# A change to a kernel

A Trainium2 kernel in Tile. Each change is traced through the code before it is run; then its result is given, and at the end why.

## The inputs

The reference program's inputs, by name, type and shape:

~~~text
x: float32 [6250, 128]
src: int32 [206250]
dst: int32 [206250]
edge_type_9: int32 [206250]
L0_gnn_W: float32 [128, 128]
L0_gnn_b: float32 [128]
L1_gnn_W_msg: float32 [128, 128]
L1_gnn_b_msg: float32 [128]
L1_gnn_edge_embed: float32 [9, 128]
L1_gnn_W_ih: float32 [384, 128]
L1_gnn_W_hh: float32 [384, 128]
L1_gnn_b_ih: float32 [384]
L1_gnn_b_hh: float32 [384]
~~~

## The kernel

This version passes the check below. Parts that the changes do not touch are left out, as marked.

~~~python
import itertools
from contextlib import ExitStack
import concourse.bass as bass
import concourse.tile as tile
from concourse import mybir
from concourse.bass import ds
from concourse.masks import make_identity
from concourse._compat import with_exitstack
F32 = mybir.dt.float32
BF16 = mybir.dt.bfloat16
F32R = mybir.dt.float32r
I32 = mybir.dt.int32
I16 = mybir.dt.int16
AF = mybir.ActivationFunctionType
ALU = mybir.AluOpType
AX = mybir.AxisListType
PSUM = bass.MemoryType.PSUM
DRAM = bass.MemoryType.DRAM
P = 128
N = 6250
NB = 49
NP = NB * P
H = 128
TYPES = 9
E = 206250
GT = 16
NG = 101
NT = NG * GT
CB = 7
NCH = NB // CB
EPS = 1e-5
HALF = P // 2
WP = 125
WB = 25
ROWS = 3
GB = 4
NW = NP // 2
TW = 32
SPAN = 32
CODES = NB + 1
DC = 2 * P
FRONT = [(0, P)] + [(d, DC) for d in range(P, NP, DC)]
HP = 7
SPL = 3
LEVELS = 4
BY_ACT = (0, 2, 4, 6)
NARROW = 1
BACK = [(0, 3 * P)] + [(d, min(4 * P, NP - d)) for d in range(3 * P, NP, 4 * P)]
def spread(n, k):
    return [n * (i + 1) // k for i in range(k)]
def general(tc, bad_i, x, src, dst, etype, w0T, b0, wmsgT, b_msg, emb, wihT, whhT, b_ih, b_hh, out):
# ... lines 52 to 55 left out
    with tc.If(bad), ExitStack() as ctx:
        dram = ctx.enter_context(tc.tile_pool(name="g_dram", bufs=1, space=DRAM))
        one = ctx.enter_context(tc.tile_pool(name="g_one", bufs=1))
        psp = ctx.enter_context(tc.tile_pool(name="g_ps", bufs=1, space=PSUM))
        xg = dram.tile([NP, H], F32, name="xg")
        hg = dram.tile([NP, H], F32, name="hg")
        table = dram.tile([NP, H], F32, name="table_g")
        outg = dram.tile([NP, H], F32, name="outg")
        counts = dram.tile([NP, TYPES], F32, name="counts_g")
        ident = one.tile([P, P], F32, name="g_ident")
        make_identity(nc, ident)
        ones = one.tile([P, P], F32, name="g_ones")
        nc.vector.memset(ones, 1.0)
        eps = one.tile([P, 1], F32, name="g_eps")
        nc.vector.memset(eps, EPS)
        iota = one.tile([P, P], F32, name="g_iota")
        nc.gpsimd.iota(iota, pattern=[[1, P]], base=0, channel_multiplier=0,
                       allow_small_or_imprecise_dtypes=True)
        starts = one.tile([P, NB], F32, name="g_starts")
        nc.gpsimd.iota(starts, pattern=[[P, NB]], base=0, channel_multiplier=0,
                       allow_small_or_imprecise_dtypes=True)
        w0 = one.tile([P, H], F32, name="g_w0")
        wmsg = one.tile([P, H], F32, name="g_wmsg")
        wih = one.tile([P, 3 * H], F32, name="g_wih")
        whh = one.tile([P, 3 * H], F32, name="g_whh")
        rows_b = one.tile([1, 5 * H], F32, name="g_rows_b")
        bhh_row = one.tile([1, 2 * H], F32, name="g_bhh_row")
        emb_sb = one.tile([TYPES, H], F32, name="g_emb")
        bmsg_sb = one.tile([TYPES, H], F32, name="g_bmsg")
        for to, of in (
            (w0, w0T),
            (wmsg, wmsgT),
            (wih, wihT),
            (whh, whhT),
            (rows_b[:, : 3 * H], b_ih.unsqueeze(0)),
# ... lines 91 to 99 left out
        zero = one.tile([P, H], F32, name="g_zero")
# ... lines 101 to 103 left out
        deg = one.tile([P, NB], F32, name="g_deg")
        nc.vector.memset(deg, 0.0)
        low_i = one.tile([P, GT], I32, name="g_low_i")
        idx = one.tile([P, GT], I32, name="g_idx")
        to_i = one.tile([P, GT], I32, name="g_to_i")
        typ_i = one.tile([P, GT], I32, name="g_typ_i")
        val = one.tile([P, GT], F32, name="g_val")
        hot = one.tile([P, GT, P], F32, name="g_hot")
        hot_n = one.tile([P, GT, NB], F32, name="g_hot_n")
        def one_hot(to, values, n):
            nc.vector.tensor_tensor(
                to,
                values.unsqueeze(2).to_broadcast([P, GT, n]),
                iota[:, :n].unsqueeze(1).to_broadcast([P, GT, n]),
                ALU.is_equal,
            )
        with tc.For_i(0, NG) as g:
# ... lines 121 to 127 left out
            ps = psp.tile([P, NB], F32, name="g_deg_ps")
# ... lines 129 to 131 left out
        norm = one.tile([P, NB], F32, name="g_norm")
        nc.vector.tensor_scalar(norm, deg, 1.0, None, op0=ALU.max)
        nc.scalar.activation(norm, norm, AF.Sqrt)
        nc.vector.reciprocal(norm, norm)
        xb = one.tile([P, H], F32, name="g_xb")
        f = one.tile([P, H], F32, name="g_f")
        st = one.tile([P, 6], F32, name="g_st")
        mv = one.tile([P, 2], F32, name="g_mv")
        rstd = one.tile([P, 1], F32, name="g_rstd")
        def layernorm():
            nc.vector.bn_stats(st, xb)
            nc.vector.bn_aggr(mv, st)
            nc.scalar.activation(rstd, mv[:, 1:2], AF.Sqrt, bias=eps)
            nc.vector.reciprocal(rstd, rstd)
            nc.vector.tensor_scalar(f, xb, mv[:, 0:1], 0.0, op0=ALU.subtract, op1=ALU.max)
            nc.vector.tensor_scalar(f, f, rstd, None, op0=ALU.mult)
# ... lines 148 to 152 left out
        rows = one.tile([P, GT, H], F32, name="g_rows")
        acc = one.tile([P, P], F32, name="g_acc")
        tacc = one.tile([P, TYPES], F32, name="g_tacc")
        hot_t = one.tile([P, GT, TYPES], F32, name="g_hot_t")
        def sums_to(w, of, types):
# ... lines 158 to 160 left out
            with tc.For_i(0, NG) as g:
# ... lines 162 to 172 left out
                ps = psp.tile([P, P], F32, name="g_acc_ps")
# ... lines 174 to 176 left out
                if types:
# ... lines 178 to 180 left out
                    pt = psp.tile([P, TYPES], F32, name="g_typ_ps")
# ... lines 182 to 184 left out
        with tc.For_i(0, NB) as w:
# ... lines 186 to 188 left out
            ps = psp.tile([P, H], F32, name="g_l0_ps")
# ... lines 190 to 196 left out
        cnt = one.tile([P, TYPES], F32, name="g_cnt")
        cntT = one.tile([TYPES, P], F32, name="g_cntT")
        hT = one.tile([P, P], F32, name="g_hT")
        msg = one.tile([P, P], F32, name="g_msg")
        rz = one.tile([P, 2 * H], F32, name="g_rz")
        n = one.tile([P, H], F32, name="g_n")
        with tc.For_i(0, NB) as w:
# ... lines 204 to 207 left out
            pt = psp.tile([P, P], F32, name="g_turn")
            nc.tensor.transpose(pt[:TYPES, :], cnt, ident)
            nc.vector.tensor_copy(cntT, pt[:TYPES, :])
            pm = psp.tile([P, P], F32, name="g_msg_ps")
# ... lines 212 to 214 left out
            ph = psp.tile([P, P], F32, name="g_turn")
            nc.tensor.transpose(ph, f, ident)
            nc.vector.tensor_copy(hT, ph)
            pg = psp.tile([P, 4 * H], F32, name="g_gates")
# ... lines 219 to 251 left out
):
# ... lines 253 to 255 left out
    const = ctx.enter_context(tc.tile_pool(name="const", bufs=1))
    early = ctx.enter_context(ExitStack())
    dram = ctx.enter_context(tc.tile_pool(name="dram", bufs=1, space=DRAM))
    flat = dram.tile([NT + 1, 2 * 4 * HALF], I16, name="flat")
    types_d = dram.tile([SPL * TYPES, NP], BF16, name="types_d")
    adj_d = [dram.tile([P, NB, n], BF16, name=f"adj_d{c}") for c, (_, n) in enumerate(BACK)]
    ident = const.tile([P, P], F32, name="ident")
    make_identity(nc, ident)
    ident_b = const.tile([P, P], BF16, name="ident_b")
    nc.vector.tensor_copy(ident_b, ident)
    ones = const.tile([P, P], F32, name="ones")
    nc.vector.memset(ones, 1.0)
    eps = const.tile([P, 1], F32, name="eps")
    nc.vector.memset(eps, EPS)
    iota = const.tile([P, P + 1], BF16, name="iota")
    nc.gpsimd.iota(iota, pattern=[[1, P + 1]], base=0, channel_multiplier=0,
                   allow_small_or_imprecise_dtypes=True)
    iota_1 = const.tile([P, P], BF16, name="iota_1")
    nc.vector.tensor_copy(iota_1, iota[:, 1:])
    xs = const.tile([P, NB, H], F32, name="xs")
    rstd = const.tile([P, NB], F32, name="rstd")
    sh = const.tile([P, NB], F32, name="sh")
    b0_b = const.tile([P, H], F32, name="b0_b")
    w0_sb = const.tile([P, H], F32, name="w0_sb")
    bih = const.tile([P, 3], F32, name="bih")
    bhh = const.tile([P, 3], F32, name="bhh")
    brz = const.tile([P, 2], F32, name="brz")
    emb_s = const.tile([SPL * TYPES, H], BF16, name="emb_s")
    reach = const.tile([P, NB], F32, name="reach")
    leave = const.tile([P, NB, len(BACK)], F32, name="leave")
    once = early.enter_context(tc.tile_pool(name="once", bufs=1))
    lo_t = once.tile([P, NW, 2], BF16, name="lo_t")
    code_t = once.tile([P, NW, 2], BF16, name="code_t")
    for t in (lo_t, code_t):
        nc.vector.memset(t[:, WP * WB :, :], 0.0)
    hot = [early.enter_context(tc.tile_pool(name="hot_a", bufs=1))]
    turns = itertools.count()
    def one_hot(to, twice, of):
        n, m = to.shape[1:]
        nc.vector.tensor_tensor(
            to.rearrange("p j (k t) -> p j k t", t=2),
            twice.unsqueeze(2).to_broadcast([P, n, m // 2, 2]),
            of[:, :m].rearrange("p (k t) -> p k t", t=2).unsqueeze(1).to_broadcast([P, n, m // 2, 2]),
            ALU.is_equal,
        )
    def hots(w0, place=None):
        if place is None:
            pool = hot[next(turns) % 2]
            hot_l = pool.tile([P, TW, P], BF16, name="hot_l")
            hot_c = pool.tile([P, TW, CODES], BF16, name="hot_c")
        else:
            hot_l = place[:, : TW * P].rearrange("p (t n) -> p t n", n=P)
            hot_c = place[:, TW * P : TW * (P + CODES)].rearrange("p (t n) -> p t n", n=CODES)
        one_hot(hot_l, lo_t[:, w0 : w0 + TW, :], iota)
        one_hot(hot_c, code_t[:, w0 : w0 + TW, :], iota_1)
        return hot_l, hot_c
    def run(steps, n):
        for _ in range(n):
            if next(steps, "end") == "end":
                return
    work = early.enter_context(tc.tile_pool(name="work", bufs=2, reuse_waits="tile"))
    adj_odd = early.enter_context(tc.tile_pool(name="adj_odd", bufs=1, reuse_waits="tile"))
    first_place = adj_odd.tile([P, NB, DC], BF16, name="adj").rearrange("p n d -> p (n d)")
    adj_first = first_place[:, : NB * P].rearrange("p (n d) -> p n d", d=P)
    with tc.tile_pool(name="pro", bufs=1) as pro, tc.manual_schedule(engines={mybir.EngineType.DVE}):
        look = ExitStack()
        raw = look.enter_context(tc.tile_pool(name="raw", bufs=1, side="right"))
        pps = look.enter_context(tc.tile_pool(name="turn_ps", bufs=6, space=PSUM))
        dps = look.enter_context(tc.tile_pool(name="row_ps", bufs=1, space=PSUM))
        heads = pro.tile([NG, GT], I32, name="heads")
        dst_i = raw.tile([P, NT], I32, name="dst_i")
        src_i = raw.tile([P, NT], I32, name="src_i")
        typ_i = raw.tile([P, NT], I32, name="typ_i")
        nc.sync.dma_start(out=heads, in_=dst[0, :].rearrange("(g t) -> g t", t=GT))
        nc.sync.dma_start(out=dst_i, in_=dst)
        nc.scalar.dma_start(out=src_i, in_=src)
        nc.sync.dma_start(out=typ_i, in_=etype)
        nc.vector.memset(xs[:, full, :], 0.0)
        for c in range(NCH):
            lo, hi = c * CB, min((c + 1) * CB, full)
            nc.sync.dma_start(
                out=xs[:, lo:hi, :], in_=x[lo * P : hi * P, :].rearrange("(b p) f -> p b f", p=P)
            )
        nc.sync.dma_start(out=xs[:tail, full, :], in_=x[full * P : N, :])
        emb_bmsg = work.tile([P, DC // P, H], F32, name="y", bufs=1)
        emb_f, bmsg_f = emb_bmsg[:TYPES, 0, :], emb_bmsg[:TYPES, 1, :]
        starts = raw.tile([NG, P], F32, name="starts")
        nc.gpsimd.iota(starts, pattern=[[2 * WB, P]], base=0, channel_multiplier=0,
                       allow_small_or_imprecise_dtypes=True)
        nodes = pro.tile([P, WB], F32, name="nodes")
        nc.gpsimd.iota(nodes, pattern=[[2, WB]], base=0, channel_multiplier=2 * WB,
                       allow_small_or_imprecise_dtypes=True)
        one_b = pro.tile([P, 1], BF16, name="one_b")
        nc.vector.memset(one_b, 1.0)
        less = raw.tile([NG, GT, P], BF16, name="less")
# ... lines 351 to 356 left out
        base_ps = dps.tile([P, 1], F32, name="base_ps")
        for j in range(GT):
            nc.tensor.matmul(base_ps, less[:, j, :], one_b[:NG, :], start=(j == 0), stop=(j == GT - 1))
        base = pro.tile([P, 1], F32, name="base")
        nc.vector.tensor_scalar(base, base_ps, 1.0, float(NT - SPAN + 1), op0=ALU.max, op1=ALU.min)
        nc.vector.tensor_scalar(base, base, -1.0, None, op0=ALU.add)
        base_i = pro.tile([P, 2], I32, name="base_i")
        for h in range(2):
            nc.vector.tensor_scalar(base_i[:, h : h + 1], base, float(h * HALF * NT), None, op0=ALU.add)
        span = pro.tile([P, 2, SPAN], I32, name="span")
        for h in range(2):
            nc.gpsimd.indirect_dma_start(
                out=span[:, h, :],
                out_offset=None,
                in_=dst.rearrange("p t -> (p t)").unsqueeze(1),
                in_offset=bass.IndirectOffsetOnAxis(ap=base_i[:, h : h + 1], axis=0),
            )
        nc.vector.tensor_scalar(base, base, 2.0, -1.0, op0=ALU.mult, op1=ALU.add)
        dst_f = raw.tile([P, NT], F32, name="dst_f")
        nc.scalar.copy(dst_f, dst_i)
        low_i = raw.tile([P, NT], I32, name="low_i")
        nc.vector.tensor_scalar(low_i, src_i, P - 1, None, op0=ALU.bitwise_and)
        low_b = raw.tile([P, NT], BF16, name="low_b")
        nc.scalar.copy(low_b, low_i)
        nc.vector.tensor_scalar(src_i, src_i, 7, None, op0=ALU.logical_shift_right)
        code_b = raw.tile([P, NT], BF16, name="code_b")
        nc.vector.tensor_copy(code_b, src_i)
        typ_b = raw.tile([P, NT], BF16, name="typ_b")
        nc.vector.tensor_scalar(typ_b, typ_i, 0.0, float(TYPES - 1), op0=ALU.max, op1=ALU.min)
        row_i = pro.tile([P, WB], I32, name="row_i")
        nc.vector.memset(row_i, 0.0)
        pick = raw.tile([WB, 2 * WP - WB], F32, name="pick")
        nc.gpsimd.memset(pick, 0.0)
        nc.gpsimd.tensor_copy(pick[:, WP - WB : WP], ident[:WB, :WB])
        is_less = raw.tile([P, WB, 2 * SPAN], BF16, name="is_less")
        row = pro.tile([P, WB], F32, name="row")
        def search():
            nc.vector.tensor_tensor(
                is_less,
                span.rearrange("p h t -> p (h t)").unsqueeze(1).to_broadcast([P, WB, 2 * SPAN]),
                nodes.unsqueeze(2).to_broadcast([P, WB, 2 * SPAN]),
                ALU.is_lt,
            )
        def search_sums():
            nc.vector.tensor_reduce(row, is_less, AX.X, ALU.add)
            nc.vector.tensor_scalar(row, row, base, 0.0, op0=ALU.add, op1=ALU.max)
            nc.vector.tensor_scalar(row, row, float(4 * HALF), None, op0=ALU.mult)
        st = pro.tile([P, NB, 6], F32, name="st")
        stats_left = iter(range(NB))
        def stats(n):
            for b in itertools.islice(stats_left, n):
                nc.vector.bn_stats(st[:, b, :], xs[:, b, :])
        def last_of_search():
            split = WP // WB
            row_ps = dps.tile([P, P], F32, name="row_ps")
            nc.tensor.transpose(row_ps[:WB, :], row, ident)
            row_t = raw.tile([WB, P], F32, name="row_t")
            nc.vector.tensor_copy(row_t, row_ps[:WB, :])
            stats(11)
            row2_ps = dps.tile([P, P], F32, name="row_ps")
            for r in range(split):
                nc.tensor.matmul(
                    row2_ps[:WP, :WB],
                    pick[:, WP - WB - r * WB : 2 * WP - WB - r * WB],
                    row_t[:, r:WP:split],
                    start=(r == 0),
                    stop=(r == split - 1),
                )
            nc.vector.tensor_copy(row_i[:WP, :], row2_ps[:WP, :WB])
        turned = raw.tile([P, NT // P + 1, 2, 4, HALF], I16, name="turned")
        for k0 in range(0, NT // P + 1, 4):
            k1 = min(k0 + 4, NT // P + 1)
            n = min(P, NT - k0 * P)
            for i, given in enumerate((dst_f, code_b, typ_b, low_b)):
                ps = pps.tile([P, 4, P], F32, name="turn")
                for k in range(k0, k1):
                    n = min(P, NT - k * P)
                    cols = slice(k * P, k * P + n)
                    nc.tensor.matmul(
                        ps[:n, k - k0, :],
                        given[:, cols],
                        ident if given is dst_f else ident_b,
                        start=True,
                        stop=True,
                    )
                to = turned[:n, k0:k1, :, i, :]
                halves = ps[:n, : k1 - k0, :].rearrange("p k (h j) -> p k h j", h=2)
                if i in (1, 2):
                    nc.vector.tensor_scalar(to, halves, 1.0, None, op0=ALU.add)
                else:
                    nc.scalar.copy(to, halves)
            if k0 == 0:
                stats(8)
            if k0 == 4:
                search()
            if k0 == 8:
                search_sums()
            if n == P:
                nc.sync.dma_start(
                    out=flat[k0 * P : k1 * P, :].rearrange("(k p) e -> p k e", p=P),
                    in_=turned[:, k0:k1].rearrange("p k h f e -> p k (h f e)"),
                )
            else:
                nc.sync.dma_start(out=flat[k0 * P : NT, :], in_=turned[:n, k0].rearrange("p h f e -> p (h f e)"))
        last_of_search()
        far = raw.tile([1, 4 * P], I16, name="far")
        nc.gpsimd.memset(far, -2.0)
        nc.sync.dma_start(out=flat[NT : NT + 1, :], in_=far)
        look.close()
        tab1_p = early.enter_context(tc.tile_pool(name="tab1_p", bufs=1, side="right"))
        tab1 = [
            tab1_p.tile([P, SPL, CB, H], BF16, name=f"tab1_{q}")
            if q < NARROW
            else tab1_p.tile([P, 2, CB, H], F32R, name=f"tab1_{q}")
            for q in range(NCH)
        ]
        look = ExitStack()
        wnd = look.enter_context(tc.tile_pool(name="wnd", bufs=2))
        pps = look.enter_context(tc.tile_pool(name="turn_ps", bufs=5, space=PSUM))
        tps = look.enter_context(tc.tile_pool(name="sums_ps", bufs=2, space=PSUM))
        dps = look.enter_context(tc.tile_pool(name="deg_ps", bufs=1, space=PSUM))
# ... lines 478 to 484 left out
        mine = [pro.tile([P, WB * ROWS, 2], I16, name=f"mine{d}") for d in range(2)]
        for d in range(2):
            nc.gpsimd.iota(mine[d].rearrange("p (b r) t -> p b r t", r=ROWS),
                           pattern=[[2 * WP, WB], [0, ROWS], [0, 2]], base=d, channel_multiplier=2,
                           allow_small_or_imprecise_dtypes=True)
        rows3 = SPL * TYPES
        both = 32 + rows3
        first_level = TYPES - LEVELS
        levels = pro.tile([P, LEVELS], F32, name="levels")
        nc.gpsimd.iota(levels, pattern=[[-2, LEVELS]], base=-2 * first_level - 1, channel_multiplier=0,
                       allow_small_or_imprecise_dtypes=True)
        nc.gpsimd.tensor_scalar(levels, levels, 0.5, None, op0=ALU.mult)
        sel = pro.tile([P, TYPES, both], BF16, name="sel")
        nc.gpsimd.memset(sel, 0.0)
        top = pro.tile([1, both], BF16, name="top")
        nc.gpsimd.memset(top, 0.0)
        for d in range(2):
            half = slice(d * HALF, (d + 1) * HALF)
            for k in range(TYPES):
                at = 32 * d + k
                last = at + 2 * TYPES + 1
                nc.gpsimd.memset(sel[half, k, at:last:TYPES], 1.0 if k < first_level else 0.5)
                if k > first_level:
                    nc.gpsimd.memset(sel[half, k, at - 1 : last - 1 : TYPES], -0.5)
            nc.gpsimd.memset(top[:, 32 * d + TYPES - 1 : 32 * d + rows3 : TYPES], float(HALF // 2))
        ones_b = pro.tile([TYPES, GB * WP], BF16, name="ones_b")
        nc.gpsimd.memset(ones_b, 1.0)
        counts_p = look.enter_context(tc.tile_pool(name="counts_p", bufs=1, side="right"))
        counts = counts_p.tile([rows3, NW, 2], BF16, name="counts")
        nc.gpsimd.memset(counts[:, WP * WB :, :], 0.0)
        stats(NB)
        mean = once.tile([P, NB], F32, name="mean")
        apart = pro.tile([P, NB], F32, name="apart")
        dev = once.tile([P, NB], F32, name="dev")
        nc.vector.tensor_sub(apart, st[:, :, 1], st[:, :, 4])
        nc.vector.tensor_add(dev, st[:, :, 2], st[:, :, 5])
        nc.vector.tensor_mul(apart, apart, apart)
        nc.vector.scalar_tensor_tensor(dev, apart, float(H // 4), dev, op0=ALU.mult, op1=ALU.add)
        nc.vector.tensor_scalar(dev, dev, 1.0 / H, EPS, op0=ALU.mult, op1=ALU.add)
        nc.vector.tensor_add(mean, st[:, :, 1], st[:, :, 4])
        nc.vector.tensor_add(brz, bih[:, :2], bhh[:, :2])
        nc.vector.tensor_add(emb_f, emb_f, bmsg_f)
        terms = pro.tile([TYPES, SPL, H], BF16, name="terms")
# ... lines 528 to 533 left out
        groups = [(b, min(GB, WB - b)) for b in range(0, WB, GB)]
        typ_of = {}
        def fetch(b0_, nb):
            got = wnd.tile([P, GB, ROWS, 4, HALF], I16, name="got")
            for b in range(nb):
                nc.gpsimd.indirect_dma_start(
                    out=got[:, b].rearrange("p r f j -> p (r f j)"),
                    out_offset=None,
                    in_=edges_flat,
                    in_offset=bass.IndirectOffsetOnAxis(ap=row_i[:, b0_ + b : b0_ + b + 1], axis=0),
                )
            typ_of[b0_] = wnd.tile([P, GB * WP], BF16, name="typ")
            w0_ = b0_ * WP
            turns_ = {i: pps.tile([P, 4, P], F32, name="turn") for i in (1, 0, 2)}
            n = nb * ROWS
            g = got[:, :nb].rearrange("p b r f j -> p (b r) f j")
            inside = wnd.tile([P, 2, GB * ROWS, HALF], BF16, name="inside", bufs=1)
            fields = wnd.tile([P, GB * ROWS, 3, 2, HALF], BF16, name="fields")
            for d in range(2):
                nc.vector.tensor_tensor(
                    inside[:, d, :n].rearrange("p a (j t) -> p a j t", t=2),
                    g[:, :, 0, :].rearrange("p a (j t) -> p a j t", t=2),
                    mine[d][:, b0_ * ROWS : b0_ * ROWS + n].unsqueeze(2).to_broadcast([P, n, HALF // 2, 2]),
                    ALU.is_equal,
                )
            for d in range(2):
                nc.vector.tensor_tensor(
                    fields[:, :n, :, d, :],
                    g[:, :, 1:, :],
                    inside[:, d, :n].unsqueeze(2).to_broadcast([P, n, 3, HALF]),
                    ALU.mult,
                )
            for i in (1, 0, 2):
                for b in range(nb):
                    for r in range(ROWS):
                        nc.tensor.matmul(
                            turns_[i][:, b, :],
                            fields[:, b * ROWS + r, i].rearrange("p d j -> p (d j)"),
                            ident_b,
                            start=(r == 0),
                            stop=(r == ROWS - 1),
                        )
            for i in (1, 0, 2):
                ws = turns_[i][:, :nb, :WP]
                if i == 1:
                    nc.scalar.copy(typ_of[b0_][:, : nb * WP].rearrange("j (b p) -> j b p", p=WP), ws)
                else:
                    to = (code_t, None, lo_t)[i][:, w0_ : w0_ + nb * WP, :]
                    nc.scalar.copy(
                        to.rearrange("j (b p) t -> j b p t", p=WP), ws.unsqueeze(3).to_broadcast([P, nb, WP, 2])
                    )
        def count(b0_, nb):
            n = nb * WP
            typ = typ_of.pop(b0_)[:, :n]
            sums_t = tps.tile([P, 512], F32, name="sums")
            for k in range(TYPES):
                if k < first_level:
                    m = wnd.tile([P, GB * WP], BF16, name="m_dve", bufs=6)
                    nc.vector.tensor_scalar(m[:, :n], typ, float(1 + k), None, op0=ALU.is_equal)
                else:
                    m = wnd.tile([P, GB * WP], BF16, name="m_act", bufs=4)
                    nc.scalar.activation(m[:, :n], typ, AF.Sign, bias=levels[:, k - first_level : k - first_level + 1])
                nc.tensor.matmul(sums_t[:both, :n], sel[:, k, :], m[:, :n], start=(k == 0), stop=False)
            nc.tensor.matmul(sums_t[:both, :n], top, ones_b[:1, :n], start=False, stop=True)
            for d in (0, 1):
                nc.scalar.copy(counts[:, b0_ * WP : b0_ * WP + n, d], sums_t[32 * d : 32 * d + rows3, :n])
        def degrees(c):
            blocks = slice(c * CB, (c + 1) * CB)
            deg = dps.tile([P, CB], F32, name="deg")
            for k in range(CB):
                w = (c * CB + k) * P // 2
                nc.tensor.matmul(
                    deg[:, k : k + 1],
                    counts[:TYPES, w : w + P // 2, :].rearrange("t w d -> t (w d)"),
                    ones_b[:, :1],
                    start=True,
                    stop=True,
                )
            nc.vector.scalar_tensor_tensor(
                scale[:, blocks], deg, 1.0, dev[:, blocks], op0=ALU.max, op1=ALU.mult
            )
            nc.vector.tensor_copy(reach[:, blocks], deg)
            nc.scalar.activation(scale[:, blocks], scale[:, blocks], AF.Sqrt)
        scale = once.tile([P, NB], F32, name="scale")
        shift_ = once.tile([P, NB], F32, name="shift_")
        f_of = {}
        def rows_of(c):
            blocks = slice(c * CB, (c + 1) * CB)
            nc.vector.reciprocal(scale[:, blocks], scale[:, blocks])
            nc.vector.scalar_tensor_tensor(
                shift_[:, blocks], mean[:, blocks], -0.5, scale[:, blocks], op0=ALU.mult, op1=ALU.mult
            )
            if c < NCH - 2:
                f_of[c] = wnd.tile([P, CB, H], F32, name="f1", bufs=1)
            else:
                place = wnd.tile([P, GB * ROWS, 3, 2, HALF], BF16, name="fields")
                place = place.rearrange("p a f d j -> p (a f d j)")[:, : 2 * CB * H]
                f_of[c] = place.bitcast(F32).rearrange("p (b f) -> p b f", f=H)
            for k in range(CB):
                b = c * CB + k
                to, of, by, add = f_of[c][:, k, :], xs[:, b, :], scale[:, b : b + 1], shift_[:, b : b + 1]
                if c >= NCH - 3:
                    nc.scalar.activation(to, of, AF.Identity, bias=add, scale=by)
                else:
                    nc.vector.tensor_scalar(to, of, by, add, op0=ALU.mult, op1=ALU.add)
        def terms_of(c):
            f, tab = f_of.pop(c), tab1[c]
            nc.vector.tensor_scalar(tab[:, 0], f, 0.0, None, op0=ALU.max)
            if c < NARROW:
                nc.vector.scalar_tensor_tensor(f, f, 0.0, tab[:, 0], op0=ALU.max, op1=ALU.subtract)
                nc.vector.tensor_copy(tab[:, 1], f)
                nc.vector.tensor_tensor(tab[:, 2], f, tab[:, 1], ALU.subtract)
            else:
                nc.vector.scalar_tensor_tensor(
                    tab[:, 1], f, 0.0, tab[:, 0].bitcast(F32), op0=ALU.max, op1=ALU.subtract
                )
        for i in range(NCH):
            if i >= 3:
                degrees(i - 3)
            fetch(*groups[i])
            if i >= 1:
                count(*groups[i - 1])
            if i >= 3:
                rows_of(i - 3)
                terms_of(i - 3)
        degrees(NCH - 3)
        count(*groups[NCH - 1])
        rows_of(NCH - 3)
        degrees(NCH - 2)
        early_hots = [hots(0)]
        rows_of(NCH - 2)
        degrees(NCH - 1)
        early_hots.append(hots(TW, first_place[:, NB * P :]))
        rows_of(NCH - 1)
        for c in (NCH - 3, NCH - 2, NCH - 1):
            terms_of(c)
        nc.sync.dma_start(out=types_d, in_=counts.rearrange("p w d -> p (w d)"))
        look.close()
    accp = ctx.enter_context(tc.tile_pool(name="acc_ps", bufs=2, space=PSUM, reuse_waits="tile"))
    def sums(nd, tables, pieces_of):
        acc = accp.tile([P, 512], F32, name="acc")
        twice = nd == P
        def steps():
            for q, tab in enumerate(tables):
                a = pieces_of(q)
                for i in range(HP):
                    for s in range(tab.shape[1]):
                        nc.tensor.matmul(
                            acc[:, : 2 * P].rearrange("f (t n) -> f t n", t=2) if twice else acc[:, :nd],
                            tab[:, s, i, :],
                            a[:, i, :P].unsqueeze(1).to_broadcast([P, 2, P]) if twice else a[:, i, :nd],
                            start=(q == 0 and i == 0 and s == 0),
                            stop=(q == len(tables) - 1 and i == HP - 1 and s == tab.shape[1] - 1),
                        )
                        yield
        return acc, steps()
    hot.append(early.enter_context(tc.tile_pool(name="hot_b", bufs=1)))
    with tc.tile_pool(name="adj_even", bufs=1, reuse_waits="tile") as adj_even, tc.tile_pool(
        name="wide1", bufs=3, reuse_waits="tile"
    ) as wide1p, tc.tile_pool(
        name="ev_ps", bufs=3, space=PSUM, reuse_waits="tile"
    ) as evp, tc.manual_schedule(
        engines={mybir.EngineType.PE, mybir.EngineType.Activation, mybir.EngineType.DVE}
    ):
        def build(adj, batch, parts):
            hot_l, hot_c = batch
            made = []
            for part in parts:
                ps = evp.tile([P, 2, 512], F32, name="ev")
                for j in range(8):
                    t = part * 8 + j
                    for d in range(2):
                        half = slice(d * HALF, (d + 1) * HALF)
                        nc.tensor.matmul(
                            ps[:, d, j * NB : (j + 1) * NB],
# ... lines 709 to 712 left out
                        )
                made.append((part, ps))
            for part, ps in made:
                nc.scalar.copy(
# ... lines 717 to 719 left out
        def first_layer(c, acc):
# ... lines 721 to 723 left out
            r = work.tile([P, DC], F32, name="rl", bufs=1)
# ... lines 725 to 731 left out
            y = work.tile([P, DC // P, H], F32, name="y", bufs=1)
# ... lines 733 to 735 left out
            st = work.tile([P, DC // P, 6], F32, name="st2")
            mv = work.tile([P, DC // P, 2], F32, name="mv2", bufs=3)
# ... lines 738 to 746 left out
        RUN = 32
        cast_at = {0: (1, 2), 2: (3,), 3: (4,), 4: (5,), 5: (6,)}
        TOTAL = (NARROW * SPL + (NCH - NARROW) * 2) * HP
        ROUNDS = DC // RUN
# ... lines 751 to 754 left out
        before, late = None, iter(())
        NC = len(FRONT)
        for c in range(NC + 1):
# ... lines 758 to 766 left out
            if c < NC:
                adjs[c] = (adj_even if c % 2 else adj_odd).tile([P, NB, DC], BF16, name="adj") if c > 0 else adj_first
            rounds = nd // RUN if c < NC else ROUNDS
            ends = spread(TOTAL, rounds)
            def cast(q):
                wide[q] = wide1p.tile([P, HP, DC], F32R, name="wide1")
                make = nc.scalar.copy if (q - NARROW) % 2 == 0 else nc.vector.tensor_copy
                make(wide[q][:, :, :n], done[:, q * HP : (q + 1) * HP, :n])
# ... lines 775 to 809 left out
    early_p = tc.tile_pool(name="tab2a", bufs=1, reuse_waits="tile")
    with early_p as tab2a, tc.tile_pool(name="gru_a", bufs=2, reuse_waits="tile") as gru_a, tc.tile_pool(
        name="tab2b", bufs=1, reuse_waits="tile"
    ) as tab2b, tc.tile_pool(name="f2_p", bufs=2, reuse_waits="tile") as f2p, tc.tile_pool(
        name="back", bufs=4, reuse_waits="tile"
    ) as backp, tc.tile_pool(name="gru", bufs=2, reuse_waits="tile") as gru, tc.tile_pool(name="wide", bufs=3, side="right", reuse_waits="tile") as wide, tc.tile_pool(
        name="gate_ps", bufs=1, space=PSUM
    ) as gps:
        ident_r = gru_a.tile([P, P], F32R, name="ident_r", bufs=1)
        wmsg_sb = gru_a.tile([P, H], F32, name="wmsg_sb", bufs=1)
        wih_sb = gru_a.tile([P, 3 * H], F32, name="wih_sb", bufs=1)
        whh_sb = gru_a.tile([P, 3 * H], F32, name="whh_sb", bufs=1)
        tab2 = [
            (tab2a if c < NCH - 2 else tab2b).tile([P, 2, CB, H], F32R, name=f"tab2_{c}") for c in range(NCH)
        ]
        for c in range(NCH):
            f = f2p.tile([P, CB, H], F32, name="f2")
# ... lines 827 to 835 left out
        def second_layer(d0, nd, acc):
            nb = nd // P
            b0_ = d0 // P
            types = gru_a.tile([SPL * TYPES, 512], BF16, name="types")
            nc.sync.dma_start(out=types[:, :nd], in_=types_d[:, d0 : d0 + nd])
            sum_sb = gru_a.tile([P, 512], F32, name="sum_sb")
            nc.scalar.copy(sum_sb[:, :nd], acc[:, :nd])
            hT_ps = gps.tile([P, 512], F32, name="tr")
# ... lines 844 to 852 left out
            hT = gru_a.tile([P, 512], F32, name="hT")
            nc.vector.tensor_copy(hT[:, :nd], hT_ps[:, :nd])
            yield
            msg_ps = gps.tile([P, 512], F32, name="msg_ps")
            nc.tensor.matmul(msg_ps[:, :nd], wmsg_sb, sum_sb[:, :nd], start=True, stop=False)
            nc.tensor.matmul(msg_ps[:, :nd], emb_s, types[:, :nd], start=False, stop=True)
            msg = gru.tile([P, 512], F32, name="msg")
            nc.scalar.copy(msg[:, :nd], msg_ps[:, :nd])
            yield
            gates = [gps.tile([P, 512], F32, name=f"gate{g}") for g in range(4)]
# ... lines 863 to 870 left out
            r = gru.tile([P, 512], F32, name="rg")
            z = gru.tile([P, 512], F32, name="zg")
            nc.scalar.activation(r[:, :nd], gates[0][:, :nd], AF.Sigmoid, bias=brz[:, 0:1])
            nc.scalar.activation(z[:, :nd], gates[1][:, :nd], AF.Sigmoid, bias=brz[:, 1:2])
            n = gru.tile([P, 512], F32, name="ng")
# ... lines 876 to 880 left out
            o = gru.tile([P, 512], F32, name="og")
# ... lines 882 to 885 left out
            o_ps = gps.tile([P, 512], F32, name="tr")
            for k in range(nb):
                nc.tensor.transpose(o_ps[:, k * P : (k + 1) * P], o[:, k * P : (k + 1) * P], ident)
            res = gru.tile([P, 4, H], F32, name="res")
# ... lines 890 to 900 left out
        def row_sums(q, c, piece):
            nc.vector.tensor_reduce(leave[:, q * HP : (q + 1) * HP, c], piece, AX.X, ALU.add)
        stages = 6
        before = None
        for c, (d0, nd) in enumerate(BACK):
            pieces = {}
            if 0 <= c - 2 < NB // HP:
                again = backp.tile([P, HP, 512], BF16, name="piece")
# ... lines 909 to 911 left out
            def block(q, c=c, nd=nd, pieces=pieces):
                if q not in pieces:
                    piece = backp.tile([P, HP, 512], BF16, name="piece")
                    nc.sync.dma_start(out=piece[:, :, :nd], in_=adj_d[c][:, q * HP : (q + 1) * HP, :])
                    pieces[q] = wide.tile([P, HP, 512], F32R, name="wide")
# ... lines 917 to 936 left out
        out_n = gru_a.tile([P, NB], F32, name="out_n", bufs=1)
        nc.vector.tensor_reduce(out_n, leave, AX.X, ALU.add)
        nc.vector.tensor_tensor(out_n, out_n, reach, ALU.not_equal)
        odd = gru_a.tile([P, 2], F32, name="odd", bufs=1)
# ... lines 941 to 943 left out
        odd_ps = gps.tile([P, 512], F32, name="msg_ps")
# ... lines 945 to 949 left out
def gnn_kernel(tc, *args):
    with tc.tile_pool(name="bad", bufs=1) as pool:
        bad_i = pool.tile([P, 1], I32, name="bad_i")
        by_matrix(tc, bad_i, *args)
        general(tc, bad_i, *args)
def kernel(**inputs):
# ... lines 956 to 959 left out
    def edges(name, fill):
        a = _np.asarray(inputs[name])
        a = _np.pad(a, (0, NT * P - E), constant_values=fill)
        return _np.ascontiguousarray(a.reshape(NT, P).T)
    def turned(name):
        return _np.ascontiguousarray(_np.asarray(inputs[name]).T)
    def same(name):
        return _np.ascontiguousarray(inputs[name])
    given = {
        "x": same("x"),
        "src": edges("src", N),
        "dst": edges("dst", N),
        "edge_type": edges("edge_type_9", 0),
        "L0_W_t": turned("L0_gnn_W"),
# ... lines 974 to 984 left out
    for name, a in given.items():
        arrays[f"in_{name}_dram"] = a
        args.append(nc.dram_tensor(f"in_{name}_dram", a.shape, mybir.dt.from_np(a.dtype), kind="ExternalInput").ap())
    args.append(nc.dram_tensor("out_0_dram", (N, H), F32, kind="ExternalOutput").ap())
# ... lines 989 to 993 left out
~~~

## The check

Each version is built for the chip and then run in the instruction-level simulator with its race detector on. The run must end, and the outputs must be finite and agree with the reference within bounds. A version can fail by a data race, a semaphore race, a deadlock, NaN or inf, wrong values, a read of memory that it has not written, or a refusal by the build. The simulator fills memory that was never written with NaN and refuses most reads of bytes that still belong to an earlier tile. Tile gives a tile its slot at its first write; tiles of one tag take their slots in the order in which the code first writes them, while other ready work may be reordered; a deadlock over slots is found when the kernel is built. The race detector takes semaphore waits and drains, with what follows from them, as order. Queue order serves between TensorE's matmuls and transposes, except in the row-tile case below; on another engine it does not order a compute instruction's write after an earlier compute instruction's read, whatever the distance. It also counts as data races, when nothing orders them, two engines on one PSUM bank and 32-partition quadrant, reads included; two matmuls from different row tiles of one tiling mode into one bank and quadrant; and two Pool instructions in which different Q7 cores both read or both write the same 16 partitions, the cores being counted from each operand's start partition. A wait on an engine's compute instruction covers its earlier compute instructions. Most reads of SBUF or PSUM bytes last written under another tensor's name are refused, padding included.

## Change 1, to the kernel above

~~~diff
--- before.py
+++ after.py
@@ -317,7 +317,9 @@
     adj_odd = early.enter_context(tc.tile_pool(name="adj_odd", bufs=1, reuse_waits="tile"))
     first_place = adj_odd.tile([P, NB, DC], BF16, name="adj").rearrange("p n d -> p (n d)")
     adj_first = first_place[:, : NB * P].rearrange("p (n d) -> p n d", d=P)
-    with tc.tile_pool(name="pro", bufs=1) as pro, tc.manual_schedule(engines={mybir.EngineType.DVE}):
+    with tc.tile_pool(name="pro", bufs=1) as pro, tc.manual_schedule(
+        engines={mybir.EngineType.PE, mybir.EngineType.Activation, mybir.EngineType.DVE}
+    ):
         look = ExitStack()
         raw = look.enter_context(tc.tile_pool(name="raw", bufs=1, side="right"))
         pps = look.enter_context(tc.tile_pool(name="turn_ps", bufs=6, space=PSUM))
@@ -357,6 +359,10 @@
         base_ps = dps.tile([P, 1], F32, name="base_ps")
         for j in range(GT):
             nc.tensor.matmul(base_ps, less[:, j, :], one_b[:NG, :], start=(j == 0), stop=(j == GT - 1))
+        dst_f = raw.tile([P, NT], F32, name="dst_f")
+        nc.scalar.copy(dst_f, dst_i)
+        low_i = raw.tile([P, NT], I32, name="low_i")
+        nc.vector.tensor_scalar(low_i, src_i, P - 1, None, op0=ALU.bitwise_and)
         base = pro.tile([P, 1], F32, name="base")
         nc.vector.tensor_scalar(base, base_ps, 1.0, float(NT - SPAN + 1), op0=ALU.max, op1=ALU.min)
         nc.vector.tensor_scalar(base, base, -1.0, None, op0=ALU.add)
@@ -372,15 +378,11 @@
                 in_offset=bass.IndirectOffsetOnAxis(ap=base_i[:, h : h + 1], axis=0),
             )
         nc.vector.tensor_scalar(base, base, 2.0, -1.0, op0=ALU.mult, op1=ALU.add)
-        dst_f = raw.tile([P, NT], F32, name="dst_f")
-        nc.scalar.copy(dst_f, dst_i)
-        low_i = raw.tile([P, NT], I32, name="low_i")
-        nc.vector.tensor_scalar(low_i, src_i, P - 1, None, op0=ALU.bitwise_and)
         low_b = raw.tile([P, NT], BF16, name="low_b")
         nc.scalar.copy(low_b, low_i)
         nc.vector.tensor_scalar(src_i, src_i, 7, None, op0=ALU.logical_shift_right)
         code_b = raw.tile([P, NT], BF16, name="code_b")
-        nc.vector.tensor_copy(code_b, src_i)
+        nc.scalar.copy(code_b, src_i)
         typ_b = raw.tile([P, NT], BF16, name="typ_b")
         nc.vector.tensor_scalar(typ_b, typ_i, 0.0, float(TYPES - 1), op0=ALU.max, op1=ALU.min)
         row_i = pro.tile([P, WB], I32, name="row_i")
@@ -427,7 +429,7 @@
         for k0 in range(0, NT // P + 1, 4):
             k1 = min(k0 + 4, NT // P + 1)
             n = min(P, NT - k0 * P)
-            for i, given in enumerate((dst_f, code_b, typ_b, low_b)):
+            for i, given in ((0, dst_f), (3, low_b), (2, typ_b), (1, code_b)):
                 ps = pps.tile([P, 4, P], F32, name="turn")
                 for k in range(k0, k1):
                     n = min(P, NT - k * P)
@@ -446,10 +448,9 @@
                 else:
                     nc.scalar.copy(to, halves)
             if k0 == 0:
-                stats(8)
+                search()
+                stats(4)
             if k0 == 4:
-                search()
-            if k0 == 8:
                 search_sums()
             if n == P:
                 nc.sync.dma_start(
@@ -531,24 +532,23 @@
                 nc.vector.tensor_sub(emb_f, emb_f, terms[:, s, :])
             nc.sync.dma_start(out=emb_s[s * TYPES : (s + 1) * TYPES, :], in_=terms[:, s, :])
         edges_flat = flat.rearrange("t e -> (t e)").unsqueeze(1)
-        groups = [(b, min(GB, WB - b)) for b in range(0, WB, GB)]
+        at = [0, *range(2, WB, GB), WB]
+        groups = [(b, to - b) for b, to in zip(at, at[1:])]
         typ_of = {}
+        got_of = {}
         def fetch(b0_, nb):
-            got = wnd.tile([P, GB, ROWS, 4, HALF], I16, name="got")
+            got_of[b0_] = wnd.tile([P, GB, ROWS, 4, HALF], I16, name="got")
             for b in range(nb):
                 nc.gpsimd.indirect_dma_start(
-                    out=got[:, b].rearrange("p r f j -> p (r f j)"),
+                    out=got_of[b0_][:, b].rearrange("p r f j -> p (r f j)"),
                     out_offset=None,
                     in_=edges_flat,
                     in_offset=bass.IndirectOffsetOnAxis(ap=row_i[:, b0_ + b : b0_ + b + 1], axis=0),
                 )
-            typ_of[b0_] = wnd.tile([P, GB * WP], BF16, name="typ")
-            w0_ = b0_ * WP
-            turns_ = {i: pps.tile([P, 4, P], F32, name="turn") for i in (1, 0, 2)}
+        def inside_of(b0_, nb):
             n = nb * ROWS
-            g = got[:, :nb].rearrange("p b r f j -> p (b r) f j")
+            g = got_of.pop(b0_)[:, :nb].rearrange("p b r f j -> p (b r) f j")
             inside = wnd.tile([P, 2, GB * ROWS, HALF], BF16, name="inside", bufs=1)
-            fields = wnd.tile([P, GB * ROWS, 3, 2, HALF], BF16, name="fields")
             for d in range(2):
                 nc.vector.tensor_tensor(
                     inside[:, d, :n].rearrange("p a (j t) -> p a j t", t=2),
@@ -556,6 +556,8 @@
                     mine[d][:, b0_ * ROWS : b0_ * ROWS + n].unsqueeze(2).to_broadcast([P, n, HALF // 2, 2]),
                     ALU.is_equal,
                 )
+            yield
+            fields = wnd.tile([P, GB * ROWS, 3, 2, HALF], BF16, name="fields")
             for d in range(2):
                 nc.vector.tensor_tensor(
                     fields[:, :n, :, d, :],
@@ -563,6 +565,7 @@
                     inside[:, d, :n].unsqueeze(2).to_broadcast([P, n, 3, HALF]),
                     ALU.mult,
                 )
+            turns_ = {i: pps.tile([P, 4, P], F32, name="turn") for i in (1, 0, 2)}
             for i in (1, 0, 2):
                 for b in range(nb):
                     for r in range(ROWS):
@@ -573,7 +576,12 @@
                             start=(r == 0),
                             stop=(r == ROWS - 1),
                         )
+            yield
+            w0_ = b0_ * WP
+            typ_of[b0_] = wnd.tile([P, GB * WP], BF16, name="typ")
             for i in (1, 0, 2):
+                if i == 0:
+                    yield
                 ws = turns_[i][:, :nb, :WP]
                 if i == 1:
                     nc.scalar.copy(typ_of[b0_][:, : nb * WP].rearrange("j (b p) -> j b p", p=WP), ws)
@@ -586,43 +594,55 @@
             n = nb * WP
             typ = typ_of.pop(b0_)[:, :n]
             sums_t = tps.tile([P, 512], F32, name="sums")
-            for k in range(TYPES):
-                if k < first_level:
-                    m = wnd.tile([P, GB * WP], BF16, name="m_dve", bufs=6)
-                    nc.vector.tensor_scalar(m[:, :n], typ, float(1 + k), None, op0=ALU.is_equal)
-                else:
-                    m = wnd.tile([P, GB * WP], BF16, name="m_act", bufs=4)
-                    nc.scalar.activation(m[:, :n], typ, AF.Sign, bias=levels[:, k - first_level : k - first_level + 1])
-                nc.tensor.matmul(sums_t[:both, :n], sel[:, k, :], m[:, :n], start=(k == 0), stop=False)
+            masks = []
+            for k in range(first_level, TYPES):
+                m = wnd.tile([P, GB * WP], BF16, name="m_act", bufs=4)
+                nc.scalar.activation(m[:, :n], typ, AF.Sign, bias=levels[:, k - first_level : k - first_level + 1])
+                masks.append((k, m))
+            yield
+            for k in range(first_level):
+                m = wnd.tile([P, GB * WP], BF16, name="m_dve", bufs=6)
+                nc.vector.tensor_scalar(m[:, :n], typ, float(1 + k), None, op0=ALU.is_equal)
+                masks.append((k, m))
+            yield
+            for i, (k, m) in enumerate(masks):
+                nc.tensor.matmul(sums_t[:both, :n], sel[:, k, :], m[:, :n], start=(i == 0), stop=False)
             nc.tensor.matmul(sums_t[:both, :n], top, ones_b[:1, :n], start=False, stop=True)
+            yield
             for d in (0, 1):
                 nc.scalar.copy(counts[:, b0_ * WP : b0_ * WP + n, d], sums_t[32 * d : 32 * d + rows3, :n])
+        deg_of = {}
         def degrees(c):
-            blocks = slice(c * CB, (c + 1) * CB)
-            deg = dps.tile([P, CB], F32, name="deg")
+            deg_of[c] = dps.tile([P, CB], F32, name="deg")
             for k in range(CB):
                 w = (c * CB + k) * P // 2
                 nc.tensor.matmul(
-                    deg[:, k : k + 1],
+                    deg_of[c][:, k : k + 1],
                     counts[:TYPES, w : w + P // 2, :].rearrange("t w d -> t (w d)"),
                     ones_b[:, :1],
                     start=True,
                     stop=True,
                 )
+        def scales(c):
+            blocks = slice(c * CB, (c + 1) * CB)
+            deg = deg_of.pop(c)
             nc.vector.scalar_tensor_tensor(
                 scale[:, blocks], deg, 1.0, dev[:, blocks], op0=ALU.max, op1=ALU.mult
             )
             nc.vector.tensor_copy(reach[:, blocks], deg)
+        def root(c):
+            blocks = slice(c * CB, (c + 1) * CB)
             nc.scalar.activation(scale[:, blocks], scale[:, blocks], AF.Sqrt)
-        scale = once.tile([P, NB], F32, name="scale")
-        shift_ = once.tile([P, NB], F32, name="shift_")
-        f_of = {}
-        def rows_of(c):
+        def shifts(c):
             blocks = slice(c * CB, (c + 1) * CB)
             nc.vector.reciprocal(scale[:, blocks], scale[:, blocks])
             nc.vector.scalar_tensor_tensor(
                 shift_[:, blocks], mean[:, blocks], -0.5, scale[:, blocks], op0=ALU.mult, op1=ALU.mult
             )
+        scale = once.tile([P, NB], F32, name="scale")
+        shift_ = once.tile([P, NB], F32, name="shift_")
+        f_of = {}
+        def rows_of(c, mine_, others):
             if c < NCH - 2:
                 f_of[c] = wnd.tile([P, CB, H], F32, name="f1", bufs=1)
             else:
@@ -632,9 +652,9 @@
             for k in range(CB):
                 b = c * CB + k
                 to, of, by, add = f_of[c][:, k, :], xs[:, b, :], scale[:, b : b + 1], shift_[:, b : b + 1]
-                if c >= NCH - 3:
+                if k in others:
                     nc.scalar.activation(to, of, AF.Identity, bias=add, scale=by)
-                else:
+                elif k in mine_:
                     nc.vector.tensor_scalar(to, of, by, add, op0=ALU.mult, op1=ALU.add)
         def terms_of(c):
             f, tab = f_of.pop(c), tab1[c]
@@ -647,24 +667,52 @@
                 nc.vector.scalar_tensor_tensor(
                     tab[:, 1], f, 0.0, tab[:, 0].bitcast(F32), op0=ALU.max, op1=ALU.subtract
                 )
-        for i in range(NCH):
-            if i >= 3:
-                degrees(i - 3)
-            fetch(*groups[i])
-            if i >= 1:
-                count(*groups[i - 1])
-            if i >= 3:
-                rows_of(i - 3)
-                terms_of(i - 3)
+        ACT_ROWS = 3
+        fetch(*groups[0])
+        for i in range(len(groups)):
+            if i + 1 < len(groups):
+                fetch(*groups[i + 1])
+            new = inside_of(*groups[i])
+            old = count(*groups[i - 1]) if i >= 1 else iter(())
+            c = i - 3
+            run(old, 1)
+            run(new, 1)
+            if c >= 0:
+                degrees(c)
+                scales(c)
+                root(c)
+            run(new, 1)
+            run(old, 1)
+            run(new, 1)
+            if c >= 0:
+                shifts(c)
+                rows_of(c, range(ACT_ROWS, CB), range(ACT_ROWS))
+            run(new, 1)
+            run(old, 2)
+            if c >= 0:
+                terms_of(c)
+        assert len(groups) == NCH
+        old = count(*groups[NCH - 1])
+        run(old, 1)
         degrees(NCH - 3)
-        count(*groups[NCH - 1])
-        rows_of(NCH - 3)
+        scales(NCH - 3)
+        root(NCH - 3)
         degrees(NCH - 2)
+        run(old, 1)
+        shifts(NCH - 3)
+        scales(NCH - 2)
+        root(NCH - 2)
+        rows_of(NCH - 3, (), range(CB))
+        run(old, 2)
         early_hots = [hots(0)]
-        rows_of(NCH - 2)
+        shifts(NCH - 2)
+        rows_of(NCH - 2, (), range(CB))
         degrees(NCH - 1)
+        scales(NCH - 1)
+        root(NCH - 1)
         early_hots.append(hots(TW, first_place[:, NB * P :]))
-        rows_of(NCH - 1)
+        shifts(NCH - 1)
+        rows_of(NCH - 1, (), range(CB))
         for c in (NCH - 3, NCH - 2, NCH - 1):
             terms_of(c)
         nc.sync.dma_start(out=types_d, in_=counts.rearrange("p w d -> p (w d)"))
~~~

### Trace

1. Hunks in order.
- H1: `manual_schedule` in the prologue now covers PE, Activation and DVE.
- H2/H3: `dst_f` and `low_i` move above `base`; the `code_b` cast moves to ScalarE.
- H4: order of `given` becomes i = 0, 3, 2, 1 (tag `turn`, 6 bufs).
- H5: `search()` at k0 = 0, `search_sums()` at k0 = 4, `stats(8)` becomes `stats(4)`.
- H6: `groups` re-cut; `fetch` split from generator `inside_of` (tags `got`, `inside`, `fields`, `typ`, `turn` with 5 bufs).
- H7: `count` becomes a generator (`m_act` 4, `m_dve` 6, `sums` 2); `degrees` split into `degrees`, `scales`, `root` (`deg` 1 buf), and `shifts` taken out of `rows_of`; rows divided between engines.
- H8: new driver loop and tail.

2. H2 to H5. `low_i` still reads `src_i` before the in-place shift, both on DVE. `code_b` holds values up to 48 (6250 >> 7), exact in ScalarE's fp32 and in bf16. `i` stays paired with its tensor, so `turned[..., i, :]` is unchanged. `search` follows the `span` gathers. `stats`: 4 + 11, and `stats(NB)` drains the remaining 34. `search_sums` precedes `last_of_search`. These close.

3. H6, groups. `range(2, 25, 4)` gives 2, 6, 10, 14, 18, 22, so `at` = [0, 2, 6, 10, 14, 18, 22, 25]. Groups: (0,2), (2,4), (6,4), (10,4), (14,4), (18,4), (22,3). Seven groups, each at most GB, so the assert holds. Columns of `counts` (`b0_ * WP` onward): G0 0–250, G1 250–750, G2 750–1250, G3 1250–1750, G4 1750–2250, G5 2250–2750, G6 2750–3125. The memset covers only `counts[:, WP * WB :, :]`, 3125–3136.

4. Are the generators run to the end? `run(steps, n)` calls `next` n times. `inside_of` has yields after `inside`, after the matmuls, and at `i == 0` (after the `typ` copy); the fourth `next` copies `code_t` and `lo_t`. The loop calls `run(new, 1)` four times, which completes it. `count` has three yields and a last part holding the `counts` copies; `run(old,1)`, `run(old,1)`, `run(old,2)` completes it. `typ_of.pop` at trip i finds the entry set in trip i−1.

5. Does `degrees(c)` read only columns already written? It reads `counts[:TYPES, w : w + 64, :]` with `w = (7c + k) * 64`, so columns 448c to 448(c+1). At trip i, `degrees(i-3)` is traced after `run(old, 1)` and `run(new, 1)`, before the copies of G(i−1), which come in `run(old, 2)`. Written at that point: groups up to i−2.
- i = 3, c = 0: needs 448; G1 ends at 750.
- i = 4, c = 1: needs 896; G2 ends at 1250.
- i = 5, c = 2: needs 1344; G3 ends at 1750.
- i = 6, c = 3: needs 1792; G4 ends at 2250.
All four are covered.

6. The tail. After the loop G5 is written, up to 2750. `old = count(G6)`, `run(old, 1)` emits only the Sign masks. `degrees(4)` needs 1792–2240, covered. `degrees(NCH - 2)` = `degrees(5)` reads 2240–2688: last k = 6 gives w = 41·64 = 2624, ending 2688, below 2750. The suspicion that it precedes G6's copies closes through the re-cut groups. `degrees(6)` reads 2688–3136 and follows `run(old, 2)`, which writes 2750–3125; G5's copies give the columns up to 2750 and the memset 3125–3136.

7. `deg`, one buffer, with engines in program order. Tail order: `degrees(4)`, `scales(4)`, `degrees(5)`, `scales(5)`, count matmuls, `degrees(6)`. `degrees(5)` on PE waits for `scales(4)` on DVE, traced earlier. `scales(5)` follows G6's DVE masks and `shifts(4)`, which need `typ` and `root(4)`, both earlier. Every release precedes the next first write.

8. Slots of the other tags.
- `got` (2): `fetch(i+1)` needs tile i−1 released, read last in trip i−1. The copies are on GpSimd and `got_of.pop` follows the set.
- `m_act` (4): four tiles written, read by matmuls in `run(old, 2)` of the same trip; the next four come a trip later. Exactly four live.
- `m_dve` (6): five live.
- `typ` (2): tile i is written in the third `run(new)`, after tile i−1's last reader (`run(old,1)` second); two live at most.
- `turn` (5): three per trip, all copied within the trip.
- `inside` (1): read by `fields` within the trip.
- `sums` (2): one per trip.
- `f1` (1): c = 0..3 consumed by `terms_of(c)` in their trips; c = 4 held until the end, with no later `f1` tile.
- `fields` (2): `place` for c = 5 and 6 follows G5's and G6's tiles, whose matmuls are traced earlier. Both are read by `terms_of` last.
- `hots(0)` takes `hot_a` once here.
No instruction waits on a slot freed by a later-traced instruction, so program order on three engines is a valid order.

9. Accumulation in `sums_t`. `start=(i == 0)` is on the first issued matmul (k = 5), writing `[:both, :n]`, 59 partitions, quadrants 0 and 1; all later ones write the same region, and `top` closes it. The Trainium skill, "PSUM — Partial Sum Buffer", states that the first flag clears the bits over the bank and written quadrants. The summands are ±0.5, 1 and 32, exact in any order. In `degrees` each single matmul carries `start=True` and nothing accumulates.

10. PSUM collisions. `deg` is written by PE and read by DVE only. `turns_` and `sums_t` are read by ScalarE only. In the `turned` loop each `ps` has one reading engine. Banks stay 5 + 2 + 1 = 8. No new pairing arises.

11. `rows_of(c, range(3, 7), range(3))`: k 0–2 on ScalarE, k 3–6 on DVE, disjoint slices, all seven written; the tail passes `range(CB)` as `others`. `scale` and `shift_` are defined before the first call. Order per c is `scales`, `root`, `shifts`, `rows_of`, with dependencies tracked by Tile. `lo_t` and `code_t` are complete for `hots` after trip 6. Tile sizes are unchanged, so space does not grow.

12. Lines 351–356, 478–484 and 528–533 are left out, as are parts of `build`, `first_layer`, `block`, `second_layer`; the verdict does not rest on them. This trace does not settle how `manual_schedule` treats slots.

13. No fault was found. The riskiest new access is `degrees(NCH - 2)` reading `counts` up to column 2688 ahead of G6's copies; `at = [0, *range(2, WB, GB), WB]` closes it, since G5 ends at 2750 and is copied in trip 6. The remaining risk is a slot deadlock under the wider manual schedule, which step 8 does not show. The forecast is a pass.

Verdict before the run: it passes the check (chance of passing: 82 in 100).

### Result

The version passed the check.

## Why change 1 passed

A near version read memory that it had not written, or went out of bounds:

~~~text
RuntimeError: Attempt to read data for sbuf tensor counts_411 (id: 65) accessed memory that's potentially conflicting with
  - dst_i_137 (line 328, id: 28)
~~~

From that version to this one:

~~~diff
--- before.py
+++ after.py
@@ -581,4 +581,6 @@
             typ_of[b0_] = wnd.tile([P, GB * WP], BF16, name="typ")
             for i in (1, 0, 2):
+                if i == 0:
+                    yield
                 ws = turns_[i][:, :nb, :WP]
                 if i == 1:
@@ -677,24 +679,26 @@
             run(new, 1)
             if c >= 0:
-                shifts(c)
-            if 0 <= c + 1 < NCH:
-                degrees(c + 1)
+                degrees(c)
+                scales(c)
+                root(c)
+            run(new, 1)
+            run(old, 1)
             run(new, 1)
             if c >= 0:
+                shifts(c)
                 rows_of(c, range(ACT_ROWS, CB), range(ACT_ROWS))
-            run(old, 1)
             run(new, 1)
             run(old, 2)
             if c >= 0:
                 terms_of(c)
-            if 0 <= c + 1 < NCH:
-                scales(c + 1)
-                root(c + 1)
         assert len(groups) == NCH
         old = count(*groups[NCH - 1])
         run(old, 1)
-        shifts(NCH - 3)
+        degrees(NCH - 3)
+        scales(NCH - 3)
+        root(NCH - 3)
         degrees(NCH - 2)
         run(old, 1)
+        shifts(NCH - 3)
         scales(NCH - 2)
         root(NCH - 2)
@@ -702,9 +706,9 @@
         run(old, 2)
         early_hots = [hots(0)]
+        shifts(NCH - 2)
+        rows_of(NCH - 2, (), range(CB))
         degrees(NCH - 1)
-        shifts(NCH - 2)
         scales(NCH - 1)
         root(NCH - 1)
-        rows_of(NCH - 2, (), range(CB))
         early_hots.append(hots(TW, first_place[:, NB * P :]))
         shifts(NCH - 1)
~~~

The exposed place is `degrees(c)`, which reads `counts` columns 448c to 448(c+1). Those columns are written by the last part of `count`, run by `run(old, 2)` at the end of a trip, so at trip i only groups up to i−2 are in place. The rule comes from the check and the message: most reads of SBUF or PSUM bytes last written under another tensor's name are refused.

With `c = i - 3` and `degrees(c)`, trips 3 to 6 need columns up to 448, 896, 1344 and 1792, against 750, 1250, 1750 and 2250 written. In the tail, `degrees(NCH - 2)` needs 2688 against 2750.

The near version called `degrees(c + 1)` under `if 0 <= c + 1 < NCH`, one trip earlier. At trip 2, `degrees(0)` needs 448 columns while only group (0, 2) has been copied, columns 0 to 250. Its matmul k = 3 reads columns 192 to 256 and is likely the first refused; the message names the tensors, not the instruction. `raw` and `counts_p` are both `side="right"`, and `counts_p` opens after `raw` closes, which fits `counts_411` meeting the bytes of `dst_i_137`. Trips 3 to 5 would also fall short (896/750, 1344/1250, 1792/1750; not run). The pass settles nothing about the chip.

The trace in hindsight. Step 5 decided it: its column counts for trips 3 to 6 recount correctly, and the near version broke exactly there. Steps 6 and 13 credit the wrong line: "closes through the re-cut groups" and "`at = ...` closes it". The old groups had G5 ending at column 3000; the re-cut lowers that to 2750, leaving 62 columns. What closes the reads is where the `degrees` calls stand relative to `run(old, 2)`. Step 2's "both on DVE" gives no order for the shift after the read of `src_i`; Tile's tracked dependency does. Step 8 argues only from the traced order, and steps 12 and 13 leave open how `manual_schedule` treats slots; the run settles that doubt for this version: no deadlock.

To carry over. When producers are turned into generators and interleaved with consumers, or the group sizes are re-cut, tabulate for every trip the last column written at the point where each read is traced against the last column it reads, starting with the first trip, where the group is shortest.
